# A change to a kernel

A Trainium2 kernel in raw Bass. Each change is traced through the code before it is run; then its result is given, and at the end why.

## The inputs

From the reference program:

~~~python
kernel_name = 'mk_sandwich_d1_jaxref_r8_0ef9d7'
~~~

The reference program's inputs, by name, type and shape:

~~~text
L0_attn_x: float32 [4, 1024, 128]
L0_attn_Wq: float32 [128, 128]
L0_attn_bq: float32 [128]
L0_attn_Wk: float32 [128, 32]
L0_attn_bk: float32 [32]
L0_attn_Wv: float32 [128, 32]
L0_attn_bv: float32 [32]
L0_attn_ln_g: float32 [128]
L0_attn_ln_b: float32 [128]
L0_attn_Wo: float32 [128, 128]
L0_attn_bo: float32 [128]
L0_ffn_Wq: float32 [128, 128]
L0_ffn_bq: float32 [128]
L0_ffn_Wk: float32 [128, 128]
L0_ffn_bk: float32 [128]
L0_ffn_Wv: float32 [128, 128]
L0_ffn_bv: float32 [128]
L0_ffn_Wo: float32 [128, 128]
L0_ffn_bo: float32 [128]
L0_ffn_gW: float32 [128, 8]
L0_ffn_gb: float32 [8]
L0_ffn_W1: float32 [8, 128, 256]
L0_ffn_b1: float32 [8, 256]
L0_ffn_W2: float32 [8, 256, 128]
L0_ffn_b2: float32 [8, 128]
L0_ffn_ln1_g: float32 [128]
L0_ffn_ln1_b: float32 [128]
L0_ffn_ln2_g: float32 [128]
L0_ffn_ln2_b: float32 [128]
~~~

## The kernel

This version passes the check below. Parts that the changes do not touch are left out, as marked.

~~~python
import concourse.bass as bass
from concourse import mybir
from contextlib import ExitStack
FP32 = mybir.dt.float32
BF16 = mybir.dt.bfloat16
ALU = mybir.AluOpType
ACT = mybir.ActivationFunctionType
AX = mybir.AxisListType
B, N, D = 4, 1024, 128
P = 128
H, HD = 16, 8
KVH = 4
E, FF = 8, 256
NT = N // P
HG = 4
UNITS = B * H // HG
UPB = H // HG
CH = 512
NC = N // CH
QPARTS = [0, 0, 0, 1, 1, 2]
KPARTS = [0, 1, 2, 0, 1, 0]
NB = len(QPARTS)
ROWS = NB * HD
MROWS = 3
VW = HG * (HD + 1)
VPAD = 60
SCALE = float(HD) ** -0.5
EPS = 1e-5
NEG = -1e30
LEAD = 4
RING = 3
PRING = 4
TSLOT = 4
def wait(eng, sem, value):
    if isinstance(value, int) and value <= 0:
        return
    eng.wait_ge(sem, value)
class Plan:
    def __init__(self, causal):
        self.causal = causal
        self.steps = [(c, kt) for c in range(NC) for kt in range(NT)
                      if not causal or kt * P < (c + 1) * CH]
        self.n = len(self.steps)
        self.rows = []
        for qt in range(NT):
            for half in range(NC):
                width = min(CH, (qt + 1) * P - half * CH) if causal else CH
                if width > 0:
                    self.rows += [(qt, half, width, g, r) for g in range(2) for r in range(2)]
        self.nr = len(self.rows)
        self.per = self.nr // self.n
        assert self.per == 4 and self.nr == 4 * self.n
        self.used_slots = self.nr + 1
        self.slots = -(-self.used_slots // RING) * RING
    def off(self, c, kt):
        return max(0, kt * P - c * CH) if self.causal else 0
    def first(self, c, kt):
# ... lines 58 to 89 left out
def sandwich(nc, x_d, wq1, bq1, wk1, bk1, wv1, bv1, lng1, lnb1, wo1, bo1,
# ... lines 91 to 93 left out
    def sb(name, shape, dt=FP32):
        return ctx.enter_context(nc.sbuf_tensor(name, shape, dt))
    def dram(name, shape, dt):
        return nc.dram_tensor(name, shape, dt, kind="Internal").ap()
    def sem(name):
        return ctx.enter_context(nc.semaphore(name))
    with ctx:
        q_st = [dram(f"q_st{a}", (UNITS, HG, NB, HD, N), BF16) for a in range(2)]
        k_st = [dram(f"k_st{a}", (UNITS, HG, NB, HD, N), BF16) for a in range(2)]
        v_st = [dram(f"v_st{a}", (UNITS, N, VW), FP32) for a in range(2)]
        o_st = [dram(f"o_st{a}", (UNITS, HG, HD + 1, N), FP32) for a in range(2)]
        wq_s = [sb(f"wq{a}", [P, D]) for a in range(2)]
        wk_s = [sb(f"wk{a}", [P, D]) for a in range(2)]
        wv_s = [sb(f"wv{a}", [P, D]) for a in range(2)]
        wo_s = [sb(f"wo{a}", [P, D]) for a in range(2)]
        bq_s = [sb(f"bq{a}", [P, 1]) for a in range(2)]
        bk_s = [sb(f"bk{a}", [P, 1]) for a in range(2)]
        bv_s = [sb(f"bv{a}", [P, D]) for a in range(2)]
        bo_s = [sb(f"bo{a}", [P, D]) for a in range(2)]
        lng_s, lnb_s = sb("lng", [P, 1]), sb("lnb", [P, 1])
# ... lines 114 to 121 left out
        mask_k = sb("mask_k", [P, P], BF16)
        before_e = sb("before_e", [P, E, E])
        X = sb("X", [P, B, NT * D])
        XH = sb("XH", [P, B, NT * D])
# ... lines 126 to 137 stand in the diff
        res, div = sb("res", [P, NT * D]), sb("div", [P, NT * D])
        QS = [sb(f"QS{p}", [P, 2, N], BF16) for p in range(2)]
        KS = [[sb(f"KS{p}{h}", [P, 2, N], BF16) for h in range(2)] for p in range(2)]
        QR = [[sb(f"QR{p}{h}", [P, 2, N], BF16) for h in range(2)] for p in range(2)]
        KR = [sb(f"KR{p}", [P, 2, N], BF16) for p in range(2)]
        VS = [sb(f"VS{p}", [P, NT, VPAD]) for p in range(2)]
        PR = [sb(f"PR{p}", [P, HG, CH]) for p in range(PRING)]
        OS = [sb(f"OS{c}", [P, CH]) for c in range(NC)]
        mx = [sb(f"mx{p}", [P, NT, 4, 2]) for p in range(2)]
        nm, nm2 = sb("nm", [P, NT * 4]), sb("nm2", [P, NT * 4])
# ... lines 148 to 153 stand in the diff
        acc = [flat(PR[0], k) for k in range(2)]
        hT = [PR[1][:, 2 * k:2 * k + 2, :] for k in range(2)]
        cmp1, cmp2 = (PR[2][:, k, :].rearrange("p (t e f) -> p t e f", t=NT, e=E) for k in range(2))
# ... lines 157 to 160 left out
        PS = ctx.enter_context(nc.psum_tensor("PS", [P, 8, CH], FP32))
        TB = 0
        AC = 4
        RB = 5
        x_loaded = [sem("x_first_loaded"), sem("x_rest_loaded")]
        weights_loaded = [sem(f"weights{a}_loaded") for a in range(2)]
        const_ready = sem("const_ready")
        const_dve = sem("const_dve")
        cleared, CLEARED = sem("cleared"), 4
# ... lines 170 to 189 left out
                     ((l1g_s, l1g), (l1b_s, l1b), (l2g_s, l2g), (l2b_s, l2b))]
        LOADED = [16 * len(part) for part in loads]
        def signals(phase, names):
# ... lines 193 to 200 stand in the diff
        tail = signals("tail", TAIL)
        ATT = ("row_ready row_read chain max_ready scores_a scores_b exp_a exp_b pv_done "
               "acc_copied")
        att = [signals(f"att{a}", ATT) for a in range(2)]
        for a in range(2):
            for name, n in (("row_loaded", 2), ("main_loaded", 2), ("maxrow_loaded", 2), ("o_stored", NC)):
                att[a][name] = [sem(f"att{a}_{name}{p}") for p in range(n)]
        plans = [Plan(True), Plan(False)]
        class Chain:
            def __init__(self, eng, counts, base):
                self.eng, self.counts, self.base, self.n = eng, counts, base, 0
            def link(self, ins):
# ... lines 213 to 244 stand in the diff
            return lambda t: PS[:, bank + t // 4, (t % 4) * D:(t % 4 + 1) * D]
        def wide(v):
            return v[:, :].rearrange("p (a d) -> p a d", a=1).to_broadcast([P, NT, D])
        def banks(bank):
            return PS[:, bank:bank + 2, :].rearrange("p c (t d) -> p (c t) d", d=D)
        def tiles(buf):
# ... lines 251 to 260 stand in the diff
        def transpose_tiles(bank, src):
            for t in range(NT):
                ins = nc.tensor.transpose(PS[:, bank + t // 4, (t % 4) * P:(t % 4 + 1) * P],
                                          src[:, t * P:(t + 1) * P], ident[:, :])
            return ins
        def transpose_outputs(o_banks, l_bank):
            transpose_tiles(o_banks, oT)
            for t in range(NT):
                ins = nc.tensor.transpose(PS[:, l_bank, t * H:(t + 1) * H], lT[:, t * P:(t + 1) * P],
                                          ident[0:H, 0:H])
            return ins
        def load_outputs(sp, signal, a, b):
# ... lines 273 to 464 stand in the diff
                for p in range(2):
                    body(2 * i + p, p, i)
            with eng.Fori(1, UNITS // 2 - 1) as i:
# ... lines 468 to 474 left out
        def att_pe(pe, a):
            S, pl = att[a], plans[a]
            def row_scores(v, vp, vi, r):
# ... lines 478 to 481 left out
                wait(pe, S["row_read"], pl.before(v, x))
                bank = RB + x % RING
# ... lines 484 to 491 left out
            def transpose_maxima(v, vp, stream):
                pe.wait_ge(S["max_ready"], v + 1)
                wait(pe, S["row_read"], pl.before(stream, TSLOT))
                bank = PS[:, RB + TSLOT % RING, :].bitcast(BF16)
# ... lines 496 to 500 left out
            def scores(u, p, i, s, g):
                c, kt = pl.steps[s]
                off = pl.off(c, kt)
                done, signal = (S["exp_a"], S["scores_a"]) if g == 0 else (S["exp_b"], S["scores_b"])
# ... lines 505 to 533 left out
            def body(u, p, i):
                for s in range(pl.n):
                    more = pl.stream(u, s)
                    nxt = (u, p, i, s + 1) if s + 1 < pl.n else (*ahead(u, p, i, 1), 0)
                    run_next = not (isinstance(nxt[0], int) and nxt[0] == UNITS)
                    old = (u, p, s - 1) if s else (u - 1, 1 - p, pl.n - 1)
                    run_old = not (isinstance(old[0], int) and old[0] < 0)
                    def maxima(count):
                        for _ in range(count):
                            while more:
                                v, r = more.pop(0)
                                if r is None:
                                    transpose_maxima(v, (p + 1) % 2, v + 1)
                                else:
                                    d = 1 if s + LEAD < pl.n else 2
                                    _, vp, vi = ahead(u, p, i, d)
                                    row_scores(v, vp, vi, r)
                                    break
                    anew = pl.steps[old[2]][1] == 0
                    if run_next:
                        scores(*nxt, 0)
                    maxima(1)
                    if run_old and not anew:
                        values(*old, 0)
                    maxima(1)
                    if run_next:
                        scores(*nxt, 1)
                    maxima(1)
                    if run_old and not anew:
                        values(*old, 1)
                    maxima(1)
                    if run_old and anew:
                        values(*old, 0)
                        values(*old, 1)
# ... lines 568 to 579 left out
        def att_dve(dve, a):
# ... lines 581 to 590 left out
            def parts_of_max(v, vp):
# ... lines 592 to 601 left out
                ins = nc.vector.tensor_tensor(m4[:, :, :, 2, :], f2, m4[:, :, :, 1, :], ALU.subtract)
# ... lines 603 to 612 left out
            def body(u, p, i):
                for s in range(pl.n):
                    for v, r in pl.stream(u, s):
                        if r is None:
                            _, vp, vi = ahead(u, p, i, 1)
                            rows_of_max(v, vp, vi, v + 1)
                        else:
                            d = 1 if s + LEAD < pl.n else 2
                            row_max(v, (p + d) % 2, r)
# ... lines 622 to 629 left out
        def att_act(act, a):
            S, pl = att[a], plans[a]
            def exps(u, s, g):
                c, kt = pl.steps[s]
                off = pl.off(c, kt)
                ready, signal = (S["scores_a"], S["exp_a"]) if g == 0 else (S["scores_b"], S["exp_b"])
# ... lines 636 to 645 left out
            def body(u, p, i):
                for s in range(pl.n):
                    exps(u, s, 0)
                    exps(u, s, 1)
                    if s == 1 and not (isinstance(u, int) and u == 0):
                        copy_outputs(u - 1, NC - 1)
                    if s > 1 and pl.last(s - 2):
                        copy_outputs(u, pl.steps[s - 2][0])
            pairwise(act, body)
            copy_outputs(UNITS - 1, NC - 1)
        def att_sp(sp, a):
            S, pl = att[a], plans[a]
            def load_stacks(u, q_dst, k_dst, signal):
                for st, dst in ((q_st[a], q_dst), (k_st[a], k_dst)):
                    for hp in range(2):
                        buf = dst[hp] if isinstance(dst, list) else dst
                        sp.dma_start(buf[64 * hp:64 * hp + ROWS, :, :],
                                     st.rearrange("u (g r) c d n -> u r (c d) g n", r=2)[u][hp]
                                     ).then_inc(signal, 16)
            def load_main(u, p):
                load_stacks(u, QS[p], KS[p], S["main_loaded"][p])
                sp.dma_start(VS[p][:, :, 0:VW], v_st[a].rearrange("u (t p) w -> u p t w", p=P)[u]
                             ).then_inc(S["main_loaded"][p], 16)
            def load_row(u, p):
                load_stacks(u, QR[p], KR[p], S["row_loaded"][p])
            def load_maxima(u, p):
                sp.wait_ge(S["row_read"], pl.used(u + 1, TSLOT))
                for hp in range(2):
                    for m in range(MROWS):
                        row = 2 * MROWS * hp + 2 * m
                        sp.dma_start(QS[p][64 * hp + ROWS + m:64 * hp + ROWS + m + 1, :, :],
                                     mrow[p][row:row + 2, :]).then_inc(S["maxrow_loaded"][p], 16)
            def store(u, c):
                sp.wait_ge(S["acc_copied"], NC * u + c + 1)
                for h in range(HG):
                    sp.dma_start(o_st[a][u][h, :, c * CH:(c + 1) * CH], OS[c][32 * h:32 * h + HD + 1, :]
                                 ).then_inc(S["o_stored"][c], 16)
            def body(u, p, i):
                last = isinstance(u, int) and u + 1 >= UNITS
                if not last:
                    sp.wait_ge(S["scores_a"], pl.n * u + 3)
                    load_main(u + 1, 1 - p)
                if not (isinstance(u, int) and u + 2 >= UNITS):
                    sp.wait_ge(S["row_ready"], pl.used(u, pl.nr))
                    load_row(u + 2, p)
                store(u, 0)
# ... lines 692 to 700 stand in the diff
                sp.wait_ge(S["o_stored"][c], 64 * UNITS)
        SLOTS = NC * E
        WORK, SMALL = 5, 7
# ... lines 704 to 710 left out
        def tail_sp(sp):
            S = tail
            def store(b):
                sp.wait_ge(S["out_ready"], b + 1)
                sp.dma_start(out_d.rearrange("b (t p) d -> b p t d", p=P)[b], tiles(res)
                             ).then_inc(S["out_stored"], 16)
            for b in range(B):
                wait(sp, S["ol_psum"], b)
                load_outputs(sp, S["ol_loaded"], 1, b)
            for b in range(B):
                store(b)
            sp.wait_ge(S["out_stored"], 16 * B)
        def tail_dve(dve):
# ... lines 724 to 747 stand in the diff
                    dve.wait_ge(S["xf_ready"], b + 1)
                elif n == 7:
                    dve.wait_ge(S["logit_psum"], b + 1)
# ... lines 751 to 754 left out
                    V.tensor_tensor(lg[:, :, :], lg[:, :, :], rows(gs), ALU.subtract).then_inc(S["shifted"], 1)
# ... lines 756 to 761 left out
                other = ge[:, :, :].rearrange("p t (a e) -> p t a e", a=1).to_broadcast([P, NT, E, E])
# ... lines 763 to 769 left out
                elif n == 10:
                    ch.link(V.reduce_sum(lg[:, :, :], cmp1[:, :, :, :], AX.X))
                    V.scalar_tensor_tensor(wt[b % 2][:, :, :], lg[:, :, :], 2.0, ge[:, :, :], ALU.is_lt,
                                           ALU.mult).then_inc(S["wt_ready"], 1)
                    dve.wait_ge(S["wt_ready"], b + 1)
            def experts(b):
                def add(n):
                    c, e = n // E, n % E
                    y = acc[b % 2]
                    if e == 0:
                        part = slice(c * CH, (c + 1) * CH)
# ... lines 781 to 787 left out
                    for t in range(4):
                        tt = 4 * c + t
                        yt = y[:, tt * D:(tt + 1) * D]
                        ins = V.scalar_tensor_tensor(yt, PS[:, 2 + n % 2, t * D:(t + 1) * D],
                                                     wt[b % 2][:, tt, e:e + 1], yt, ALU.mult, ALU.add)
                    ins.then_inc(S["e_added"], 1)
                return add
            def after(b, n):
# ... lines 796 to 813 stand in the diff
            for n in range(SLOTS):
                before(0, n)
            for b in range(B):
                pieces(dve, b, before, experts(b), after)
            for n in range(SLOTS):
# ... lines 819 to 828 stand in the diff
                if n == 1:
# ... lines 830 to 836 stand in the diff
                elif n == 8:
                    act.wait_ge(S["shifted"], b + 1)
                    nc.scalar.activation(ge[:, :, :], lg[:, :, :], ACT.Exp).then_inc(S["exp_ready"], 1)
# ... lines 840 to 842 left out
            def relus(m):
                e = m % E
                for f in range(2):
                    act.wait_ge(S["h_psum"], 2 * m + f + 1)
                    nc.scalar.activation(hT[m % 2][:, f, :], PS[:, f, :], ACT.Relu,
                                         bias=b1_s[:, e, f:f + 1]).then_inc(S["h_ready"], 1)
            def experts(b):
                def next_relus(n):
                    if SLOTS * b + n + 1 < SLOTS * B:
                        relus(SLOTS * b + n + 1)
# ... lines 853 to 859 stand in the diff
            for b in range(B):
                pieces(act, b, before, experts(b), after)
            for n in range(SLOTS):
                after(B - 1, n)
        def tail_pe(pe):
            S = tail
            def before(b, n):
                if n == 0:
                    pe.wait_ge(S["ol_loaded"], 32 * (b + 1))
                    wait(pe, S["wT_ready"], b)
                    transpose_outputs(WORK, SMALL).then_inc(S["ol_psum"], 1)
                elif n == 1:
                    pe.wait_ge(S["o_ready"], b + 1)
                    transpose_tiles(WORK, div).then_inc(S["on_psum"], 1)
# ... lines 874 to 879 left out
                elif n == 6:
                    pe.wait_ge(S["xf_ready"], b + 1)
                    transpose_tiles(WORK, xf[b % 2]).then_inc(S["xf_psum"], 1)
                elif n == 7:
                    pe.wait_ge(S["xt_ready"], b + 1)
# ... lines 885 to 894 left out
            def hidden(m):
                b, c, e = m // SLOTS, m % SLOTS // E, m % E
                if m == 0 or m % SLOTS == 0:
                    pe.wait_ge(S["xt_ready"], b + 1)
                for f in range(2):
                    wait(pe, S["h_ready"], 2 * (m - 1) + f + 1)
# ... lines 901 to 903 left out
            def second(m):
                e = m % E
                pe.wait_ge(S["h_ready"], 2 * m + 2)
                wait(pe, S["e_added"], m - 1)
# ... lines 908 to 913 left out
            def bias(b, c):
                pe.wait_ge(S["wT_ready"], b + 1)
                wait(pe, S["acc_begun"], NC * b + c)
# ... lines 917 to 936 left out
        def _(sp):
            sp.dma_start(spread(X[:, 0, :]), x_view[0]).then_inc(x_loaded[0], 16)
            for dst, src in loads[0]:
                sp.dma_start(dst, src, allow_slow_non_contiguous=True).then_inc(weights_loaded[0], 16)
            for b in range(1, B):
# ... lines 942 to 951 stand in the diff
        def _(dve):
            for p in range(2):
                nc.vector.memset(mx[p][:, :, :, :], 3e38)
# ... lines 955 to 966 left out
        def _(act):
# ... lines 968 to 973 left out
        def _(pool):
# ... lines 975 to 986 left out
            nc.gpsimd.memset(vsb[:, :, :, :], 1.0).then_inc(cleared, 1)
            for buf in (*KS[0], *KS[1], *QR[0], *QR[1], *QS, *KR, *VS):
                ins = nc.gpsimd.memset(buf[:, :, :], 0.0)
            for h in range(2):
                ins.then_inc(cleared, 1)
                pool.wait_ge(cleared, h + 2)
# ... lines 993 to 999 left out
        def _(pe):
# ... lines 1001 to 1023 left out
~~~

## The check

Each version is built for the chip and then run in the instruction-level simulator with its race detector on. The run must end, and the outputs must be finite and agree with the reference within bounds. A version can fail by a data race, a semaphore race, a deadlock, NaN or inf, wrong values, a read of memory that it has not written, or a refusal by the build. The simulator fills memory that was never written with NaN and refuses most reads of bytes that still belong to an earlier tile.

## Change 1, to the kernel above

~~~diff
--- before.py
+++ after.py
@@ -126,12 +126,8 @@
         xT = sb("xT", [P, N])
         nat = sb("nat", [P, NT * D])
         nat2 = sb("nat2", [P, NT * D])
-        bnst = sb("bnst", [P, NT, 6])
-        mean, dif = sb("mean", [P, NT]), sb("dif", [P, NT])
-        std = sb("std", [P, NT])
-        rstd = sb("rstd", [P, NT])
-        qf = [sb("qf", [P, N]), sb("kf", [P, N])]
-        parts = [[sb(f"part{t}{j}", [P, N], BF16) for j in range(3)] for t in range(2)]
+        bnst, dif = sb("bnst", [P, NT, 6]), sb("dif", [P, NT])
+        mean, std, rstd = ([sb(f"{name}{k}", [P, NT]) for k in range(2)] for name in ("mean", "std", "rstd"))
         vsb = sb("vsb", [P, NT, H, HD + 1])
         oT, lT, rl = sb("oT", [P, N]), sb("lT", [H, N]), sb("rl", [P, NT * H])
         bqs_s = [sb(f"bqs{a}", [P, 1]) for a in range(2)]
@@ -148,6 +144,15 @@
         mparts = [sb(f"mparts{p}", [P, NT, 2, MROWS, 2], BF16) for p in range(2)]
         mrow = [sb(f"mrow{p}", [4 * MROWS, N], BF16) for p in range(2)]
         flat = lambda buf, k: buf[:, 2 * k:2 * k + 2, :].rearrange("p a n -> p (a n)")
+        norm = [nat[:, :], flat(PR[0], 0)]
+        work = [nat2[:, :], flat(PR[0], 1)]
+        featT = [xT[:, :], flat(PR[1], 0)]
+        qf = [[sb(f"{name}f", [P, N])[:, :], other] for name, other in
+              (("q", flat(PR[1], 1)), ("k", flat(PR[2], 0)))]
+        parts = [[[sb(f"part{t}{j}", [P, N], BF16)[:, :] for j in range(3)] for t in range(2)],
+                 [[part[:, 2 * k:2 * k + 2, :].rearrange("p a n -> p (a n)").bitcast(BF16)[:, i * N:(i + 1) * N]
+                   for part, k, i in row] for row in
+                  (((PR[2], 1, 0), (PR[2], 1, 1), (PR[3], 0, 0)), ((PR[3], 0, 1), (PR[3], 1, 0), (PR[3], 1, 1)))]]
         lg, ge = sb("lg", [P, NT, E]), sb("ge", [P, NT, E])
         wt = [sb(f"wt{p}", [P, NT, E]) for p in range(2)]
         gs = sb("gs", [P, NT])
@@ -193,8 +198,11 @@
             return {name: sem(f"{phase}_{name}") for name in names.split()}
         PREP = ("chain ol_loaded ol_psum o_ready var_ready std_ready ln_ready ln_psum lnt_ready y_psum "
                 "bqs_ready x_ready x_kept xh_ready xh_kept xt_psum xt_ready q_psum k_psum v_psum q_taken k_taken "
-                "q_rounded k_rounded q_rest k_rest q_parts k_parts v_ready qst_stored kst_stored vst_stored")
+                "q_first k_first q_second k_second q_rest k_rest q_parts k_parts v_ready vst_stored")
         prep = [signals(f"prep{a}", PREP) for a in range(2)]
+        for a in range(2):
+            for name in ("qst_stored", "kst_stored"):
+                prep[a][name] = [sem(f"prep{a}_{name}{k}") for k in range(2)]
         TAIL = ("chain ol_loaded ol_psum o_ready on_psum on_ready y_psum var_ready std_ready xf_ready "
                 "xf_psum xt_ready logit_psum shifted exp_ready wt_ready wt_psum wT_ready bias_psum "
                 "acc_begun h_psum h_ready e_psum e_added out_ready out_stored")
@@ -213,32 +221,39 @@
                 self.n += 1
                 ins.then_inc(self.counts, 1)
                 self.eng.wait_ge(self.counts, self.base + self.n)
-        def variance(chain, src, S):
-            for t in range(NT):
-                ins = nc.vector.bn_stats(bnst[:, t, :], src(t))
-            chain.link(ins)
-            mean_e, sq_e, mean_o, sq_o = (bnst[:, :, k] for k in (1, 2, 4, 5))
-            nc.vector.tensor_tensor(mean[:, :], mean_e, mean_o, ALU.add)
-            nc.vector.tensor_tensor(dif[:, :], mean_e, mean_o, ALU.subtract)
-            chain.link(nc.vector.scalar_tensor_tensor(std[:, :], sq_e, D * EPS, sq_o, ALU.add, ALU.add))
-            nc.vector.tensor_scalar(mean[:, :], mean[:, :], 0.5, None, ALU.mult)
-            chain.link(nc.vector.scalar_tensor_tensor(dif[:, :], dif[:, :], D / 4.0, dif[:, :],
-                                                      ALU.mult, ALU.mult))
-            nc.vector.tensor_tensor(std[:, :], std[:, :], dif[:, :], ALU.add).then_inc(S["var_ready"], 1)
-        def deviation(dve, chain, S, at):
-            dve.wait_ge(S["std_ready"], at)
-            chain.link(nc.vector.reciprocal(rstd[:, :], std[:, :]))
-        def norm_stats(dve, chain, src, S, at):
-            variance(chain, src, S)
-            deviation(dve, chain, S, at)
-        def root(act, S, at):
-            act.wait_ge(S["var_ready"], at)
-            nc.scalar.activation(std[:, :], std[:, :], ACT.Sqrt, scale=1.0 / D).then_inc(S["std_ready"], 1)
-        def normalise(dst, src):
-            for t in range(NT):
-                ins = nc.vector.tensor_scalar(dst[:, t * D:(t + 1) * D], src(t),
-                                              mean[:, t:t + 1], rstd[:, t:t + 1], ALU.subtract, ALU.mult)
-            return ins
+        class Norms:
+            def __init__(self, S):
+                self.S, self.n = S, 0
+            def ask(self, chain, src):
+                k = self.n % 2
+                self.n += 1
+                for t in range(NT):
+                    ins = nc.vector.bn_stats(bnst[:, t, :], src(t))
+                chain.link(ins)
+                mean_e, sq_e, mean_o, sq_o = (bnst[:, :, j] for j in (1, 2, 4, 5))
+                nc.vector.tensor_tensor(mean[k][:, :], mean_e, mean_o, ALU.add)
+                nc.vector.tensor_tensor(dif[:, :], mean_e, mean_o, ALU.subtract)
+                chain.link(nc.vector.scalar_tensor_tensor(std[k][:, :], sq_e, D * EPS, sq_o, ALU.add, ALU.add))
+                nc.vector.tensor_scalar(mean[k][:, :], mean[k][:, :], 0.5, None, ALU.mult)
+                chain.link(nc.vector.scalar_tensor_tensor(dif[:, :], dif[:, :], D / 4.0, dif[:, :],
+                                                          ALU.mult, ALU.mult))
+                nc.vector.tensor_tensor(std[k][:, :], std[k][:, :], dif[:, :], ALU.add
+                                        ).then_inc(self.S["var_ready"], 1)
+                return self.n
+            def root(self, act):
+                k = self.n % 2
+                self.n += 1
+                act.wait_ge(self.S["var_ready"], self.n)
+                nc.scalar.activation(std[k][:, :], std[k][:, :], ACT.Sqrt, scale=1.0 / D
+                                     ).then_inc(self.S["std_ready"], 1)
+            def normalise(self, dve, chain, n, dst, src):
+                k = (n - 1) % 2
+                dve.wait_ge(self.S["std_ready"], n)
+                chain.link(nc.vector.reciprocal(rstd[k][:, :], std[k][:, :]))
+                for t in range(NT):
+                    ins = nc.vector.tensor_scalar(dst[:, t * D:(t + 1) * D], src(t), mean[k][:, t:t + 1],
+                                                  rstd[k][:, t:t + 1], ALU.subtract, ALU.mult)
+                return ins
         def tile(buf):
             return lambda t: buf[:, t * D:(t + 1) * D]
         def psum_tile(bank):
@@ -251,10 +266,10 @@
             return buf[:, :].rearrange("p (t d) -> p t d", d=D)
         def spread(x):
             return x.rearrange("p (t d) -> p t d", d=D)
-        def divide(chain, o_banks, l_bank, signal):
+        def divide(chain, dst, o_banks, l_bank, signal):
             chain.link(nc.vector.reciprocal(rl[:, :], PS[:, l_bank, 0:NT * H]))
             nc.vector.tensor_tensor(
-                div[:, :].rearrange("p (h d) -> p h d", d=HD),
+                dst.rearrange("p (h d) -> p h d", d=HD),
                 PS[:, o_banks:o_banks + 2, :].rearrange("p c (h d) -> p (c h) d", d=HD),
                 rl[:, :].rearrange("p (h a) -> p h a", a=1).to_broadcast([P, NT * H, HD]),
                 ALU.mult).then_inc(signal, 1)
@@ -273,192 +288,198 @@
             view = o_st[a].rearrange("(b u) j r n -> b (u j) r n", u=UPB)[b]
             sp.dma_start(oT[:, :], view[:, 0:HD, :]).then_inc(signal, 16)
             sp.dma_start(lT[:, :], view[:, HD, :]).then_inc(signal, 16)
-        def batches(eng, body):
-            body(0, True)
-            with eng.Fori(1, B) as b:
-                body(b, False)
-        V_BANKS = (2, 7)
+        STEPS, K_BANK, V_BANK = 9, 4, 6
+        def staggered(a, step):
+            first, apart = (0, 3) if a else (3, 1)
+            for g in range(STEPS - first + apart * (B - 1)):
+                for b in range(B):
+                    if first <= first + g - apart * b < STEPS:
+                        step(b, first + g - apart * b)
         def prep_dve(dve, a):
-            S = prep[a]
-            per = [4, 15][a]
+            S, V = prep[a], nc.vector
+            ch, norms, asked = Chain(dve, S["chain"], 0), Norms(S), {}
+            dve.wait_ge(cleared, 1)
             dve.wait_ge(weights_loaded[a], LOADED[a])
-            dve.wait_ge(cleared, 1)
-            nc.vector.tensor_scalar(bqs_s[a][:, :], bq_s[a][:, :], SCALE, None, ALU.mult
-                                    ).then_inc(S["bqs_ready"], 1)
-            def start(b, first):
-                ch = Chain(dve, S["chain"], b * per)
-                if a == 1:
+            V.tensor_scalar(bqs_s[a][:, :], bq_s[a][:, :], SCALE, None, ALU.mult).then_inc(S["bqs_ready"], 1)
+            def step(b, s):
+                y, h, q = work[b % 2], norm[b % 2], qf[0][b % 2]
+                q0, q1, q2 = parts[b % 2][0]
+                if s == 0:
                     dve.wait_ge(S["ol_psum"], b + 1)
-                    divide(ch, 0, 5, S["o_ready"])
+                    wait(dve, S["x_kept"], b - 1)
+                    divide(ch, y, 2 * (b % 2), V_BANK + 1, S["o_ready"])
                     dve.wait_ge(S["o_ready"], b + 1)
-                    norm_stats(dve, ch, tile(div), S, 3 * b + 1)
-                    normalise(div, tile(div)).then_inc(S["ln_ready"], 1)
-                    if not first:
-                        finish(b - 1)
-                        dve.wait_ge(S["x_kept"], b)
+                    asked[b] = norms.ask(ch, tile(y))
+                elif s == 1:
+                    norms.normalise(dve, ch, asked[b], y, tile(y)).then_inc(S["ln_ready"], 1)
+                elif s == 2:
                     dve.wait_ge(S["y_psum"], b + 1)
-                    ch.link(nc.vector.tensor_tensor(tiles(nat2), banks(5), wide(bo_s[0]), ALU.add))
-                    norm_stats(dve, ch, tile(nat2), S, 3 * b + 2)
-                    ch.link(normalise(nat2, tile(nat2)))
-                    nc.vector.tensor_tensor(nat2[:, :], X[:, b, :], nat2[:, :], ALU.add).then_inc(S["x_ready"], 1)
+                    ch.link(V.tensor_tensor(spread(y), banks(2 * (b % 2)), wide(bo_s[0]), ALU.add))
+                    asked[b] = norms.ask(ch, tile(y))
+                elif s == 3 and a == 1:
+                    ch.link(norms.normalise(dve, ch, asked[b], y, tile(y)))
+                    V.tensor_tensor(y, X[:, b, :], y, ALU.add).then_inc(S["x_ready"], 1)
                     dve.wait_ge(S["x_ready"], b + 1)
-                    norm_stats(dve, ch, tile(nat2), S, 3 * b + 3)
-                else:
-                    dve.wait_ge(x_loaded[0] if first else x_loaded[1], 16 if first else 16 * (B - 1))
-                    norm_stats(dve, ch, tile(X[:, b, :]), S, b + 1)
-                if a == 1 and not first:
-                    dve.wait_ge(S["xh_kept"], b)
-                if not first:
-                    dve.wait_ge(S["xt_psum"], b)
-                normalise(nat, tile(X[:, b, :] if a == 0 else nat2)).then_inc(S["xh_ready"], 1)
-                if a == 0 and not first:
-                    finish(b - 1)
-                assert ch.n == per, ch.n
-            def finish(b):
-                q, (q0, q1, q2) = qf[0][:, :], [x[:, :] for x in parts[0]]
-                dve.wait_ge(S["q_rounded"], 2 * b + 1)
-                nc.vector.tensor_tensor(q, q, q0, ALU.subtract).then_inc(S["q_rest"], 1)
-                dve.wait_ge(S["v_psum"], b + 1)
-                if not (isinstance(b, int) and b == 0):
-                    dve.wait_ge(S["vst_stored"], b * (16 * UPB))
-                for c in range(2):
-                    ins = nc.vector.tensor_tensor(
-                        vsb[:, 4 * c:4 * c + 4, :, 0:HD],
-                        PS[:, V_BANKS[c], :].rearrange("p (t h d) -> p t h d", t=4, d=HD),
-                        bv_s[a][:, :].rearrange("p (a h d) -> p a h d", a=1, d=HD).to_broadcast([P, 4, H, HD]),
-                        ALU.add)
-                ins.then_inc(S["v_ready"], 1)
-                dve.wait_ge(S["q_rounded"], 2 * b + 2)
-                nc.vector.tensor_tensor(q2, q, q1, ALU.subtract).then_inc(S["q_parts"], 1)
-            batches(dve, start)
-            finish(B - 1)
+                    asked[b] = norms.ask(ch, tile(y))
+                elif s == 3:
+                    if b < 2:
+                        dve.wait_ge(x_loaded[b], 16 if b == 0 else 16 * (B - 1))
+                    asked[b] = norms.ask(ch, tile(X[:, b, :]))
+                elif s == 4:
+                    if a == 1:
+                        wait(dve, S["xh_kept"], b - 1)
+                    wait(dve, S["xt_psum"], b - 1)
+                    norms.normalise(dve, ch, asked[b], h, tile(y if a else X[:, b, :])
+                                    ).then_inc(S["xh_ready"], 1)
+                elif s == 6:
+                    dve.wait_ge(S["v_psum"], b + 1)
+                    wait(dve, S["vst_stored"], 16 * UPB * b)
+                    for c in range(2):
+                        ins = V.tensor_tensor(
+                            vsb[:, 4 * c:4 * c + 4, :, 0:HD],
+                            PS[:, V_BANK + c, :].rearrange("p (t h d) -> p t h d", t=4, d=HD),
+                            bv_s[a][:, :].rearrange("p (a h d) -> p a h d", a=1, d=HD).to_broadcast([P, 4, H, HD]),
+                            ALU.add)
+                    ins.then_inc(S["v_ready"], 1)
+                elif s == 7:
+                    dve.wait_ge(S["q_first"], b + 1)
+                    V.tensor_tensor(q, q, q0, ALU.subtract).then_inc(S["q_rest"], 1)
+                elif s == 8:
+                    dve.wait_ge(S["q_second"], b + 1)
+                    V.tensor_tensor(q2, q, q1, ALU.subtract).then_inc(S["q_parts"], 1)
+            staggered(a, step)
             if a == 1:
                 dve.wait_ge(S["x_kept"], B)
                 dve.wait_ge(S["xh_kept"], B)
         def prep_act(act, a):
-            S = prep[a]
+            S, norms = prep[a], Norms(prep[a])
             act.wait_ge(weights_loaded[a], LOADED[a])
             act.wait_ge(S["bqs_ready"], 1)
-            def start(b, first):
-                if a == 1:
-                    root(act, S, 3 * b + 1)
+            def step(b, s):
+                w, x, (q, k) = 2 * (b % 2), featT[b % 2], (qf[0][b % 2], qf[1][b % 2])
+                two = PS[:, w:w + 2, :].rearrange("p c n -> p (c n)")
+                if s == 1:
+                    norms.root(act)
+                elif s == 2:
                     act.wait_ge(S["ln_psum"], b + 1)
-                    for c in range(2):
-                        ins = nc.scalar.activation(xT[:, c * CH:(c + 1) * CH], PS[:, 3 + c, :], ACT.Identity,
-                                                   scale=lng_s[:, :], bias=lnb_s[:, :])
-                    ins.then_inc(S["lnt_ready"], 1)
-                    if not first:
-                        finish(b - 1)
-                    root(act, S, 3 * b + 2)
-                    act.wait_ge(S["x_ready"], b + 1)
-                    nc.scalar.copy(X[:, b, :], nat2[:, :]).then_inc(S["x_kept"], 1)
-                    root(act, S, 3 * b + 3)
-                else:
-                    root(act, S, b + 1)
-                    if not first:
-                        finish(b - 1)
-                act.wait_ge(S["xt_psum"], b + 1)
-                for c in range(2):
-                    ins = nc.scalar.copy(xT[:, c * CH:(c + 1) * CH], PS[:, 3 + c, :])
-                ins.then_inc(S["xt_ready"], 1)
-                if a == 1:
-                    nc.scalar.copy(XH[:, b, :], nat[:, :]).then_inc(S["xh_kept"], 1)
-                act.wait_ge(S["q_psum"], b + 1)
-                if not first:
-                    act.wait_ge(S["q_parts"], b)
-                nc.scalar.activation(qf[0][:, :], PS[:, 5:7, :], ACT.Identity, scale=SCALE,
-                                     bias=bqs_s[a][:, :]).then_inc(S["q_taken"], 1)
-                act.wait_ge(S["k_psum"], b + 1)
-                if not first:
-                    act.wait_ge(S["k_parts"], b)
-                nc.scalar.activation(qf[1][:, :], PS[:, 3:5, :], ACT.Identity,
-                                     bias=bk_s[a][:, :]).then_inc(S["k_taken"], 1)
-                if not first:
-                    act.wait_ge(S["qst_stored"], b * (16 * NB))
-                    act.wait_ge(S["kst_stored"], b * (16 * NB))
-                act.wait_ge(S["q_taken"], b + 1)
-                nc.scalar.copy(parts[0][0][:, :], qf[0][:, :]).then_inc(S["q_rounded"], 1)
-                act.wait_ge(S["k_taken"], b + 1)
-                nc.scalar.copy(parts[1][0][:, :], qf[1][:, :]).then_inc(S["k_rounded"], 1)
-            def finish(b):
-                act.wait_ge(S["q_rest"], b + 1)
-                nc.scalar.copy(parts[0][1][:, :], qf[0][:, :]).then_inc(S["q_rounded"], 1)
-                act.wait_ge(S["k_rest"], b + 1)
-                nc.scalar.copy(parts[1][1][:, :], qf[1][:, :]).then_inc(S["k_rounded"], 1)
-            batches(act, start)
-            finish(B - 1)
+                    nc.scalar.activation(x, two, ACT.Identity, scale=lng_s[:, :], bias=lnb_s[:, :]
+                                         ).then_inc(S["lnt_ready"], 1)
+                elif s == 3 and a == 1:
+                    norms.root(act)
+                elif s == 4:
+                    if a == 1:
+                        act.wait_ge(S["x_ready"], b + 1)
+                        nc.scalar.copy(X[:, b, :], work[b % 2]).then_inc(S["x_kept"], 1)
+                    norms.root(act)
+                elif s == 5:
+                    act.wait_ge(S["xt_psum"], b + 1)
+                    nc.scalar.copy(x, two).then_inc(S["xt_ready"], 1)
+                    if a == 1:
+                        nc.scalar.copy(XH[:, b, :], norm[b % 2]).then_inc(S["xh_kept"], 1)
+                elif s == 6:
+                    act.wait_ge(S["q_psum"], b + 1)
+                    wait(act, S["q_parts"], b - 1)
+                    nc.scalar.activation(q, two, ACT.Identity, scale=SCALE, bias=bqs_s[a][:, :]
+                                         ).then_inc(S["q_taken"], 1)
+                    act.wait_ge(S["k_psum"], b + 1)
+                    wait(act, S["k_parts"], b - 1)
+                    nc.scalar.activation(k, PS[:, K_BANK:K_BANK + 2, :].rearrange("p c n -> p (c n)"),
+                                         ACT.Identity, bias=bk_s[a][:, :]).then_inc(S["k_taken"], 1)
+                    wait(act, S["qst_stored"][b % 2], 16 * NB * (b // 2))
+                    act.wait_ge(S["q_taken"], b + 1)
+                    nc.scalar.copy(parts[b % 2][0][0], q).then_inc(S["q_first"], 1)
+                    wait(act, S["kst_stored"][b % 2], 16 * NB * (b // 2))
+                    act.wait_ge(S["k_taken"], b + 1)
+                    nc.scalar.copy(parts[b % 2][1][0], k).then_inc(S["k_first"], 1)
+                elif s == 8:
+                    act.wait_ge(S["q_rest"], b + 1)
+                    nc.scalar.copy(parts[b % 2][0][1], q).then_inc(S["q_second"], 1)
+                    act.wait_ge(S["k_rest"], b + 1)
+                    nc.scalar.copy(parts[b % 2][1][1], k).then_inc(S["k_second"], 1)
+            staggered(a, step)
         def prep_pe(pe, a):
             S = prep[a]
             pe.wait_ge(weights_loaded[a], LOADED[a])
-            def start(b, first):
-                if a == 1:
+            def step(b, s):
+                w, x = 2 * (b % 2), featT[b % 2]
+                if s == 0:
                     pe.wait_ge(S["ol_loaded"], 32 * (b + 1))
-                    if not first:
-                        pe.wait_ge(S["q_taken"], b)
-                    transpose_outputs(0, 5).then_inc(S["ol_psum"], 1)
+                    wait(pe, S["q_taken"], b - 1)
+                    wait(pe, S["v_ready"], b - 1)
+                    transpose_outputs(w, V_BANK + 1).then_inc(S["ol_psum"], 1)
+                elif s == 1:
                     pe.wait_ge(S["ln_ready"], b + 1)
-                    if not first:
-                        pe.wait_ge(S["k_taken"], b)
-                    transpose_tiles(3, div).then_inc(S["ln_psum"], 1)
+                    transpose_tiles(w, work[b % 2]).then_inc(S["ln_psum"], 1)
+                elif s == 2:
                     pe.wait_ge(S["lnt_ready"], b + 1)
                     for t in range(NT):
-                        ins = nc.tensor.matmul(PS[:, 5 + t // 4, (t % 4) * D:(t % 4 + 1) * D],
-                                               xT[:, t * P:(t + 1) * P], wo_s[0][:, :], start=True, stop=True)
+                        ins = nc.tensor.matmul(PS[:, w + t // 4, (t % 4) * D:(t % 4 + 1) * D],
+                                               x[:, t * P:(t + 1) * P], wo_s[0][:, :], start=True, stop=True)
                     ins.then_inc(S["y_psum"], 1)
-                pe.wait_ge(S["xh_ready"], b + 1)
-                if not first:
-                    pe.wait_ge(S["k_taken"], b)
-                transpose_tiles(3, nat).then_inc(S["xt_psum"], 1)
-                pe.wait_ge(S["xt_ready"], b + 1)
-                if not first:
-                    pe.wait_ge(S["q_taken"], b)
-                for bank, w, signal in ((5, wq_s[a], S["q_psum"]), (3, wk_s[a], S["k_psum"])):
-                    for c in range(2):
-                        ins = nc.tensor.matmul(PS[:, bank + c, :], w[:, :], xT[:, c * CH:(c + 1) * CH],
-                                               start=True, stop=True)
-                    ins.then_inc(signal, 1)
-                if not first:
-                    pe.wait_ge(S["v_ready"], b)
-                for t in range(NT):
-                    ins = nc.tensor.matmul(PS[:, V_BANKS[t // 4], (t % 4) * D:(t % 4 + 1) * D],
-                                           xT[:, t * P:(t + 1) * P], wv_s[a][:, :], start=True, stop=True)
-                ins.then_inc(S["v_psum"], 1)
-            batches(pe, start)
+                elif s == 4:
+                    pe.wait_ge(S["xh_ready"], b + 1)
+                    wait(pe, S["q_taken"], b - 1)
+                    transpose_tiles(w, norm[b % 2]).then_inc(S["xt_psum"], 1)
+                elif s == 5:
+                    pe.wait_ge(S["xt_ready"], b + 1)
+                    wait(pe, S["k_taken"], b)
+                    for bank, weights, signal in ((w, wq_s[a], S["q_psum"]), (K_BANK, wk_s[a], S["k_psum"])):
+                        for c in range(2):
+                            ins = nc.tensor.matmul(PS[:, bank + c, :], weights[:, :], x[:, c * CH:(c + 1) * CH],
+                                                   start=True, stop=True)
+                        ins.then_inc(signal, 1)
+                    wait(pe, S["v_ready"], b)
+                    if a == 1:
+                        pe.wait_ge(S["o_ready"], min(b + 2, B))
+                    for t in range(NT):
+                        ins = nc.tensor.matmul(PS[:, V_BANK + t // 4, (t % 4) * D:(t % 4 + 1) * D],
+                                               x[:, t * P:(t + 1) * P], wv_s[a][:, :], start=True, stop=True)
+                    ins.then_inc(S["v_psum"], 1)
+            staggered(a, step)
+            for signal in ("q_taken", "k_taken", "v_ready"):
+                pe.wait_ge(S[signal], B)
         def prep_pool(pool, a):
             S = prep[a]
-            with pool.Fori(0, B) as b:
-                k, (k0, k1, k2) = qf[1][:, :], [x[:, :] for x in parts[1]]
-                pool.wait_ge(S["k_rounded"], 2 * b + 1)
-                nc.gpsimd.tensor_tensor(k, k, k0, ALU.subtract).then_inc(S["k_rest"], 1)
-                pool.wait_ge(S["k_rounded"], 2 * b + 2)
-                nc.gpsimd.tensor_tensor(k2, k, k1, ALU.subtract).then_inc(S["k_parts"], 1)
-        def prep_sp(sp, a):
+            def step(b, s):
+                k, (k0, k1, k2) = qf[1][b % 2], parts[b % 2][1]
+                if s == 7:
+                    pool.wait_ge(S["k_first"], b + 1)
+                    nc.gpsimd.tensor_tensor(k, k, k0, ALU.subtract).then_inc(S["k_rest"], 1)
+                elif s == 8:
+                    pool.wait_ge(S["k_second"], b + 1)
+                    nc.gpsimd.tensor_tensor(k2, k, k1, ALU.subtract).then_inc(S["k_parts"], 1)
+            staggered(a, step)
+        def prep_sp(sp, a, early):
             S = prep[a]
-            def start(b, first):
-                if a == 1:
-                    if not first:
-                        sp.wait_ge(S["ol_psum"], b)
-                    load_outputs(sp, S["ol_loaded"], 0, b)
-                if not first:
-                    store(b - 1)
             def store(b):
+                sp.wait_ge(S["v_ready"], b + 1)
+                vals = v_st[a].rearrange("(b u) (t p) w -> b u p t w", u=UPB, p=P)[b]
+                for u in range(UPB):
+                    sp.dma_start(vals[u], vsb[:, :, HG * u:HG * u + HG, :].rearrange("p t h d -> p t (h d)")
+                                 ).then_inc(S["vst_stored"], 16)
                 for st, which, pt, signal, ready in (
-                        (q_st[a], QPARTS, parts[0], S["qst_stored"], S["q_parts"]),
-                        (k_st[a], KPARTS, parts[1], S["kst_stored"], S["k_parts"])):
+                        (q_st[a], QPARTS, parts[b % 2][0], S["qst_stored"], S["q_parts"]),
+                        (k_st[a], KPARTS, parts[b % 2][1], S["kst_stored"], S["k_parts"])):
                     sp.wait_ge(ready, b + 1)
                     view = st.rearrange("(b u) j c d n -> b c (u j) d n", u=UPB)[b]
                     for c in range(NB):
-                        sp.dma_start(view[c], pt[which[c]][:, :]).then_inc(signal, 16)
-                sp.wait_ge(S["v_ready"], b + 1)
-                view = v_st[a].rearrange("(b u) (t p) w -> b u p t w", u=UPB, p=P)[b]
-                for u in range(UPB):
-                    sp.dma_start(view[u], vsb[:, :, HG * u:HG * u + HG, :].rearrange("p t h d -> p t (h d)")
-                                 ).then_inc(S["vst_stored"], 16)
-            batches(sp, start)
-            store(B - 1)
-            sp.wait_ge(S["qst_stored"], B * 16 * NB)
-            sp.wait_ge(S["kst_stored"], B * 16 * NB)
-            sp.wait_ge(S["vst_stored"], B * 16 * UPB)
+                        sp.dma_start(view[c], pt[which[c]]).then_inc(signal[b % 2], 16)
+            if a == 1:
+                for b in range(B):
+                    wait(sp, S["ol_psum"], b)
+                    load_outputs(sp, S["ol_loaded"], 0, b)
+            store(0)
+            store(1)
+            sp.wait_ge(S["qst_stored"][0], 16 * NB)
+            sp.wait_ge(S["kst_stored"][0], 16 * NB)
+            sp.wait_ge(S["vst_stored"], 16 * UPB)
+            early()
+            store(2)
+            store(3)
+            for k in range(2):
+                sp.wait_ge(S["qst_stored"][k], 16 * NB * (B // 2))
+                sp.wait_ge(S["kst_stored"][k], 16 * NB * (B // 2))
+            sp.wait_ge(S["vst_stored"], 16 * UPB * B)
         CHAIN = 4
         def pairwise(eng, body):
             for i in (0,):
@@ -692,9 +713,13 @@
                 if not last:
                     load_maxima(u + 1, 1 - p)
                 store(u, 1)
-            load_row(0, 0)
-            load_main(0, 0)
-            load_row(1, 1)
+            def first_loads():
+                if a == 0:
+                    sp.wait_ge(cleared, CLEARED)
+                load_row(0, 0)
+                load_row(1, 1)
+                load_main(0, 0)
+            prep_sp(sp, a, first_loads)
             load_maxima(0, 0)
             pairwise(sp, body)
             for c in range(NC):
@@ -724,24 +749,20 @@
             S, V = tail, nc.vector
             ch = Chain(dve, S["chain"], 0)
             rows = lambda v: v[:, :].rearrange("p (t a) -> p t a", a=1).to_broadcast([P, NT, E])
-            roots = [0]
-            def ask_root(src):
-                variance(ch, src, S)
-                roots[0] += 1
+            norms = Norms(S)
             def before(b, n):
                 x = xf[b % 2]
                 if n == 0:
                     dve.wait_ge(S["ol_psum"], b + 1)
-                    divide(ch, WORK, SMALL, S["o_ready"])
+                    divide(ch, div[:, :], WORK, SMALL, S["o_ready"])
                 elif n == 2:
                     dve.wait_ge(S["y_psum"], b + 1)
                     ch.link(V.tensor_tensor(tiles(x), banks(WORK), wide(bo_s[1]), ALU.add))
                     ch.link(V.tensor_tensor(x[:, :], x[:, :], XH[:, b, :], ALU.add))
                 elif n == 3:
-                    ask_root(tile(x))
+                    norms.ask(ch, tile(x))
                 elif n == 4:
-                    deviation(dve, ch, S, roots[0])
-                    ch.link(normalise(x, tile(x)))
+                    ch.link(norms.normalise(dve, ch, norms.n, x, tile(x)))
                     ch.link(V.tensor_tensor(tiles(x), tiles(x), wide(l1g_s), ALU.mult))
                 elif n == 5:
                     V.tensor_tensor(tiles(x), tiles(x), wide(l1b_s), ALU.add).then_inc(S["xf_ready"], 1)
@@ -796,18 +817,16 @@
                 y = acc[b % 2]
                 if n == 11:
                     dve.wait_ge(S["e_added"], SLOTS * (b + 1))
-                    ask_root(tile(y))
+                    norms.ask(ch, tile(y))
                 elif n == 12:
-                    deviation(dve, ch, S, roots[0])
-                    ch.link(normalise(y, tile(y)))
+                    ch.link(norms.normalise(dve, ch, norms.n, y, tile(y)))
                 elif n == 13:
                     ch.link(V.tensor_tensor(spread(y), spread(y), wide(l2g_s), ALU.mult))
                     ch.link(V.tensor_tensor(spread(y), spread(y), wide(l2b_s), ALU.add))
                 elif n == 14:
-                    ask_root(tile(y))
+                    norms.ask(ch, tile(y))
                 elif n == 15:
-                    deviation(dve, ch, S, roots[0])
-                    ch.link(normalise(y, tile(y)))
+                    ch.link(norms.normalise(dve, ch, norms.n, y, tile(y)))
                     wait(dve, S["out_stored"], 16 * b)
                     V.tensor_tensor(res[:, :], y[:, :], X[:, b, :], ALU.add).then_inc(S["out_ready"], 1)
                     dve.wait_ge(S["out_ready"], b + 1)
@@ -819,10 +838,7 @@
                 after(B - 1, n)
         def tail_act(act):
             S = tail
-            roots = [0]
-            def next_root():
-                roots[0] += 1
-                root(act, S, roots[0])
+            norms = Norms(S)
             def take(dst, src, signal):
                 nc.scalar.copy(dst, src).then_inc(signal, 1)
             def before(b, n):
@@ -830,7 +846,7 @@
                     act.wait_ge(S["on_psum"], b + 1)
                     take(oN, PS[:, WORK:WORK + 2, :].rearrange("p c n -> p (c n)"), S["on_ready"])
                 elif n == 4:
-                    next_root()
+                    norms.root(act)
                 elif n == 6:
                     act.wait_ge(S["xf_psum"], b + 1)
                     take(xTs[b % 2], PS[:, WORK:WORK + 2, :].rearrange("p c n -> p (c n)"), S["xt_ready"])
@@ -853,7 +869,7 @@
                 return next_relus
             def after(b, n):
                 if n in (12, 15):
-                    next_root()
+                    norms.root(act)
             for n in range(SLOTS):
                 before(0, n)
             relus(0)
@@ -942,10 +958,7 @@
                 sp.dma_start(spread(X[:, b, :]), x_view[b]).then_inc(x_loaded[1], 16)
             for dst, src in loads[1]:
                 sp.dma_start(dst, src, allow_slow_non_contiguous=True).then_inc(weights_loaded[1], 16)
-            prep_sp(sp, 0)
-            sp.wait_ge(cleared, CLEARED)
             att_sp(sp, 0)
-            prep_sp(sp, 1)
             att_sp(sp, 1)
             tail_sp(sp)
         @block.vector
~~~

### Trace

1. The hunks in order.
- Buffers: `mean`, `std` and `rstd` become pairs. `norm`, `work`, `featT`, `qf` and `parts` become pairs whose second member lies in `PR[0..3]`.
- Semaphores: `q_first`, `q_second`, `k_first` and `k_second` replace the rounded ones. `qst_stored` and `kst_stored` exist per parity.
- `variance`, `deviation` and `root` become class `Norms`, and `divide` takes a `dst`.
- Prep becomes `staggered` steps 0 to 8. PSUM: w = 0 or 2 (two banks), K in 4-5, V in 6-7, l in 7.
- `prep_sp` calls `early` between `store(1)` and `store(2)`.
- The attention prologue issues its loads through `first_loads`. The tail uses `Norms`, and the SP block drops two calls.

2. Space and shapes. A `PR` buffer is 4*512*4 = 8192 bytes. `flat` gives 1024 fp32, and its bitcast gives 2048 bf16, cut at 0 and 1024. `PR[0]` holds norm1 and work1, `PR[1]` featT1 and q1, `PR[2]` k1 and two parts, `PR[3]` four parts. Nothing overlaps. Only three small [P, 8] tiles are added. `flat` is defined before its first use. Lines 157-160 are not printed.

3. `Norms` order, a=1. Asks fall at s=0, 2, 3 and roots at s=1, 3, 4, with batches three steps apart. g=0: ask 1. g=2: ask 2. g=3: batch 0 normalises 2 and asks 3, then batch 1 asks 4. g=4: ACT roots 3 for (0,4), then 4 for (1,1). g=5 asks 5; g=6 normalises 5, asks 6, then batch 2 asks 7. Could ask 4 overwrite slot 1 while 2 is live? DVE has normalised 2 just before, after `std_ready` 2. At most two are outstanding, in different slots. For a=0, ask b and normalise b-1 alternate slots. In the tail the asks 3, 11, 14 meet roots 4, 12, 15. `dif` is rewritten only after a linked `bn_stats`, later in the same strict FIFO.

4. PSUM w banks. Batch 2 returns to banks 0-1. PE (2,4) for a=0 and (2,0) for a=1 wait `q_taken` >= 1, ACT's last read of batch 0. Inside a batch, divide's read is closed by `ln_ready`, the LN read by `lnt_ready`, the y read by `xh_ready`, and the transposed read by `xt_ready`.

5. Bank 7 for a=1, shared by l and V. PE (1,0) at g=3 overwrites batch 0's l; PE has already passed `ln_ready` 1, which follows the divide. V of batch 0 at g=5 waits `o_ready` >= min(2,4) = 2, so l of batch 1 is consumed. (2,0) at g=6 waits `v_ready` >= 1. V of batch 1 at g=8 waits `o_ready` 3. (3,0) at g=9 waits `v_ready` 2. V of batch 2 at g=11 waits `o_ready` 4, and batch 3 waits 4. Every handover has a wait. K is held by `k_taken` >= b.

6. SBUF reuse. norm: DVE (2,4) waits `xt_psum` 1, and `xh_kept` 1 for a=1. work: (2,0) waits `x_kept` 1. featT: ACT (2,2) or (2,5) waits on a PE increment issued after PE (0,5); matmuls complete in program order, as the Trainium skill says on TensorE, so the reads are over. q and k wait `q_parts` and `k_parts` >= b-1. parts wait 96*(b//2) on the parity semaphore, which at b=2 only `store(0)` can have raised. Parts 1 and 2 follow the same wait through `q_rest` or `k_first`.

7. Deadlock, a=0. At g=5 DVE runs (0,8), (1,7), (2,6). (2,6) needs `vst_stored` 128, thus the V DMAs of `store(1)`, behind `q_parts` 1 and `k_parts` 1. (0,8) comes earlier in that g and needs only ACT (0,8), whose `q_rest` came at g=4. ACT (2,6) needs 96 from `store(0)`, reachable. At g=6 (1,8) precedes (3,6), whose 192 needs `store(2)`, behind `q_parts` 2 and the early loads. `early` waits `cleared` 4; its increments are on printed pool lines and some left out, and the placement of `prep_pool` is left out. The visible pool code clears at its block's start.

8. Deadlock, a=1. SP waits `ol_psum` 3 before any store. PE (2,0) at g=6 needs `v_ready` 1 and `q_taken` 1, and neither needs a store. DVE (1,6) at g=9 needs 64, from `store(0)`, by then free to run. PE (3,0) needs `q_taken` 2 and `v_ready` 2, from ACT (1,6) and DVE (1,6), both ahead of their (3,0)-dependent work. PE (2,5) needs `o_ready` 4 only after that. No cycle appears.

9. Is SP's `vst_stored` >= 64 ambiguous, with the eight V DMAs of stores 0 and 1 sharing it? `store(1)` first waits `v_ready` 2. DVE raises that after its own wait for 64, when only the four DMAs of `store(0)` were issued. So batch 0's V has landed before batch 1's DMAs begin, and the wait is already met. The same argument holds at 128 and 192.

10. Early loads. Units 0 and 1 belong to batch 0, since UPB = 4. Their stacks are complete by the 96 and 64 waits, and stores 2 and 3 write units 8 to 15. For a=1 the destinations were last read in attention 0, which SP closed with the `o_stored` waits.

11. Does attention write `PR` while `store(3)` still reads parts in `PR[2]` and `PR[3]`? Exps need scores, and scores need the maxima rows in QS. `load_maxima(0, 0)` comes after `prep_sp`, with its final waits of 192 and 256. The PE wait on `maxrow_loaded` is in left-out lines, but that semaphore exists for it. Row scores can start earlier in banks 5-7; the added waits for `q_taken`, `k_taken` and `v_ready` at B guard all banks. In the return direction, DVE's first `PR[0]` write for a=1 is after `ol_psum` 2, behind all attention matmuls on PE.

12. Remaining reads. X: b=0 waits 16, b=1 waits 48, and b=2, 3 follow it. vsb: `cleared` 1 precedes the first write, and the ones column is kept. oT and lT reload after `ol_psum` >= b. bf16 parts, the fp32 subtraction on GpSimd and the PSUM reads on ACT and DVE are legal; no GpSimd operand is in PSUM.

13. Weighing. No fault was found. The riskiest new access is the parity-1 parts in `PR[2..3]` against the first exponentials, closed by `load_maxima(0, 0)` standing after the end waits of `prep_sp`; next is bank 7, closed by `pe.wait_ge(S["o_ready"], min(b + 2, B))`. What remains uncertain is left-out lines and the strictness of the semaphore check on the shared `vst_stored`. A pass is expected.

Verdict before the run: it passes the check (chance of passing: 80 in 100).

### Result

The version passed the check.

## Why change 1 passed

A near version failed with a data race:

~~~text
PsumBankConflict: PSUM bank conflict (core 0): PE WRITE(PS) and the earlier Activation READ(PS) both use PSUM bank 5, partitions 0-31, and nothing orders them: the earlier instruction is Activation instruction #26 and engine PE is only synchronized with Activation instructions through #24.
Prior Instruction I-4558 : ACT Activation wait:S[prep0_k_parts]>=2 out=[dt.float32@PR2_set:[[2048, 128], [1, 1024]]] in=[dt.float32@PS_set+2048:[[4096, 128], [1, 1024]], dt.float32@bk0_set:[[1, 128], [1, 1]], 1, 0] func=ActivationFunctionType.Identity  update:S[prep0_k_taken]++1
[cut]
~~~

From that version to this one:

~~~diff
--- before.py
+++ after.py
@@ -437,4 +437,6 @@
                     ins.then_inc(S["v_psum"], 1)
             staggered(a, step)
+            for signal in ("q_taken", "k_taken", "v_ready"):
+                pe.wait_ge(S[signal], B)
         def prep_pool(pool, a):
             S = prep[a]
~~~

The change moves the first attention loads into `early()`, ahead of `store(2)` and `store(3)`. `load_row(0, 0)` can therefore land while the last prep batches still run. Before the change, SP issued those loads only after `prep_sp` had ended, so their arrival also meant that prep had emptied its PSUM banks. Now only PE's own waits protect the banks.

Row scores use `bank = RB + x % RING`, banks 5 to 7. K occupies banks 4-5 and V occupies banks 6-7. PE's last K wait inside `step` is `wait(pe, S["k_taken"], b)`, 3 at b=3, so ACT's read for batch 3 is uncovered. The closing loop `pe.wait_ge(S[signal], B)` raises `q_taken`, `k_taken` and `v_ready` to 4.

The near version lacks only that loop. Its message names ACT's K read, at offset 2048 fp32 (bank 4 onward) with wait `prep0_k_parts` >= 2, hence batch 3, against a PE write in bank 5. The PE instruction is cut; likely it is the first row score.

The bank rule comes from the message and also from the Trainium skill's PSUM page: two engines on one bank and quadrant collide.

On a chip. No chip run of this version is shown, and a pass in the simulator leaves that open.

The trace in hindsight. The forecast was right. Step 11 decided it: "Row scores can start earlier in banks 5-7", closed by the waits at B. The near run confirms that risk, although step 13 ranked the `PR` parts and bank 7 above it. One slip is in step 1, "The SP block drops two calls": three statements go, two `prep_sp` calls and `sp.wait_ge(cleared, CLEARED)`, the last moved into `first_loads`. The recounts hold: 96, 64, 128, 192 and 256, and the g trips of steps 3, 5, 7 and 8. Step 7 (`prep_pool` placement, the fourth `cleared` increment) and step 11 (scores gated by `maxrow_loaded`) rested on left-out lines. The pass settles, for the simulator, those doubts and the shared `vst_stored`.

To carry over. When loads for the next phase are issued before the current phase ends, check which PSUM reads their old position ordered indirectly. Then find the consumer engine's own wait that covers the last batch, B and not B-1.
